# A change to a kernel

A Trainium2 kernel in raw Bass. Each change is traced through the code before it is run; then its result is given, and at the end why.

## The inputs

From the reference program:

~~~python
kernel_name = 'mk_seq_postln_d1_jaxref_r4_b46bf4'
~~~

The reference program's inputs, by name, type and shape:

~~~text
L0_attn_x: float32 [2, 2048, 256]
L0_attn_w_qkv: float32 [768, 256]
L0_attn_w_o: float32 [256, 256]
L0_attn_ln1_g: float32 [256]
L0_attn_ln1_b: float32 [256]
L0_attn_ln2_g: float32 [256]
L0_attn_ln2_b: float32 [256]
L0_attn_mlp_w1: float32 [1024, 256]
L0_attn_mlp_b1: float32 [1024]
L0_attn_mlp_w2: float32 [256, 1024]
L0_attn_mlp_b2: float32 [256]
L0_ffn_wqkv: float32 [2, 256, 1536]
L0_ffn_q_scale: float32 [2, 64]
L0_ffn_k_scale: float32 [2, 64]
L0_ffn_wo: float32 [2, 512, 256]
L0_ffn_ln_g: float32 [2, 256]
L0_ffn_ln_b: float32 [2, 256]
L0_ffn_w1: float32 [2, 256, 1364]
L0_ffn_b1: float32 [2, 1364]
L0_ffn_w2: float32 [2, 682, 256]
L0_ffn_b2: float32 [2, 256]
~~~

## The kernel

This version passes the check below. Parts that the changes do not touch are left out, as marked.

~~~python
from contextlib import ExitStack
import concourse.bass as bass
import numpy as np
from concourse import mybir
F32 = mybir.dt.float32
F32R = mybir.dt.float32r
I32 = mybir.dt.int32
ALU = mybir.AluOpType
ACT = mybir.ActivationFunctionType
AX = mybir.AxisListType
P = 128
B, SEQ, D = 2, 2048, 256
TOK = B * SEQ
NCH = TOK // P
# ... lines 15 to 19 left out
LAYERS = 2
EPS = 1e-5
# ... lines 22 to 65 left out
def a_keys(n):
    before, now = (n - 1) % 3, n % 3
    lo, hi = min(before, now), max(before, now)
    return slice(lo, hi + 1, hi - lo), (0 if now == lo else 1)
# ... lines 70 to 74 left out
def b_chunk(n):
    return 0 <= n < NCH
def b_batch_first(n):
    return n % (NCH // B) == 0
def b_out(n):
    return {NCH - 4: 1, NCH - 3: 2, NCH - 1: 4}.get(n, 5)
def b_slot(n):
    return 1 + n % 3
def b_twice(n):
# ... lines 84 to 91 stand in the diff
    return [(1, 2, 5), (3, 4, 6)][n][part] if n < 2 else 3 * n + (2, 1, 3)[part]
def b_steps():
    return range(B_FIRST, B_LAST)
def build(nc, io):
    x_state = nc.dram_tensor("x_state", ((LAYERS + 1) * TOK, D), F32, kind="Internal").ap()
    x_state_sh = nc.dram_tensor("x_state_sh", ((LAYERS + 1) * (TOK + P), P), F32, kind="Internal").ap()
    x_extra = nc.dram_tensor("x_extra", (LAYERS * NCH, 8, P), F32, kind="Internal").ap()
# ... lines 99 to 101 left out
    with ctx:
        def sbuf(name, shape, dt=F32, at=ctx):
            return at.enter_context(nc.sbuf_tensor(name, shape, dt))
        def sem(name):
            return ctx.enter_context(nc.semaphore(name))
        psum = ctx.enter_context(nc.psum_tensor("psum", [P, 8, 512], F32))
        bank = [psum[:, i, :] for i in range(8)]
        work = bank[0:3]
        scores = bank[3:5]
        probs_t = bank[5:7]
        heads_out = bank[7]
# ... lines 113 to 115 left out
        ident = sbuf("ident", [P, P])
# ... lines 117 to 129 left out
        g_mv = sbuf("g_mv", [P, 4, 2])
        g_ve = sbuf("g_ve", [P, 4])
# ... lines 132 to 138 left out
        h_hi, h_lo = b_h_hi[:, 0, :], b_h_lo[:, 0, :]
# ... lines 140 to 145 left out
        head_t, a_o = rope_in[:, 2:4, :].rearrange("p a d -> p (a d)"), mask[:]
        b_ctx = ExitStack()
        v_tok = [sbuf(f"v_tok{i}", [P, 512], at=b_ctx) for i in range(3)]
# ... lines 149 to 156 stand in the diff
        b_inv_t = sbuf("b_inv_t", [P, 512], at=b_ctx)
        b_o = sbuf("b_o", [P, 512], at=b_ctx)
        b_o_hi, b_o_lo = sbuf("b_o_hi", [P, 512], F32R, b_ctx), sbuf("b_o_lo", [P, 512], F32R, b_ctx)
        qk = [g_h32, g_z[:].rearrange("p (a c) d -> p a (c d)", a=2)]
        q_t_hi, q_t_lo = [sbuf(f"q_t_{h}", [P, 4, P], F32R, b_ctx) for h in ("hi", "lo")]
        k_t_lo = sbuf("k_t_lo", [P, 4, 4, P], F32R, b_ctx)
        sbuf("b_space", [P, 2576], at=b_ctx)
        squares = [sbuf("q_sq", [P, 2, 512], at=b_ctx), sbuf("k_sq", [P, 2, 512], at=b_ctx)]
# ... lines 165 to 169 left out
        b_ctx.close()
# ... lines 171 to 173 left out
        stats = sbuf("stats", [P, 6], at=a_ctx)
        mean_var = sbuf("mean_var", [P, 2], at=a_ctx)
        var_eps = sbuf("var_eps", [P, 1], at=a_ctx)
        rstd = sbuf("rstd", [P, 1], at=a_ctx)
# ... lines 178 to 210 left out
        SA = sems("a", """load0 load1 load2 load3 res0 res1 store0 store1 params phase_set
            ln_step ln_rstd z_ready xt_ready h32_ready h_hi h_lo
            projected v_copied qk_hi qk_lo stack_t kt_copied qt_copied
            scores_ready max_ready exp_ready pt_ready pt_copied select_ready pv_done head_copied
            out_steps o_ready o_hi o_lo y_ready""")
# ... lines 216 to 224 stand in the diff
        MB = sems("mb", mlp_names)
        def mlp_behind(layer):
            return (MLP_A, MA) if layer == 0 else (MLP_B, MB)
# ... lines 228 to 237 left out
        def sp_attention_a(sp):
# ... lines 239 to 244 left out
            def store(n):
                sp.wait_ge(S["y_ready"], n + 1)
                sp.dma_start(x_mid[n * P:n * P + P, :], y_out[:, n % 2, :]).then_inc(S[f"store{n % 2}"], 16)
            load(0)
            sp.dma_start(ident[:], io["ident"]).then_inc(consts_loaded, 16)
# ... lines 250 to 252 left out
            sp.dma_start(not_yet[:], io["not_yet"]).then_inc(S["params"], 16)
# ... lines 254 to 261 left out
            for s in range(A_FIRST, A_LAST):
                if a_chunk(s - 2):
                    store(s - 2)
                if a_chunk(s):
                    load_residual(s)
                if a_chunk(s + 3) and a_chunk(s + 3 + U):
                    sp.wait_ge(S["z_ready"], s + 4)
                    load(s + 3 + U)
                if s == 2 * U + 8:
                    for i in range(2):
                        sp.wait_ge(S[f"store{i}"], 16 + 16 * U)
                    sp_mlp(sp, MLP_A, MA, None, opening=True)
            for i in range(2):
                sp.wait_ge(S[f"store{i}"], 16 + 16 * (NCH // 2))
        def sp_attention(sp, layer, opening=False):
# ... lines 277 to 286 left out
            def store(n):
                sp.wait_ge(S["y_ready"], g0 + n + 1)
                sp.dma_start(x_mid[n * P:n * P + P, :], y_out[:, n % 2, :]).then_inc(S[f"store{n % 2}"], 16)
                sp.dma_start(x_mid_sh[n * P + 1:n * P + 1 + P, :], y_out[:, n % 2, P:D]).then_inc(S[f"store{n % 2}"], 16)
            def roll_values(n):
                sp.wait_ge(S["v_copied"], g0 + n + 1)
                if n >= 2:
                    sp.wait_ge(S["pv_done"], 2 * (g0 + n - 1) + 2)
                src, dst = v_tok[n % 3], v_roll[n % 2]
# ... lines 296 to 309 stand in the diff
                    sp.dma_start(t[:, :, 0, :].bitcast(F32), t[:, :, b_slot(n), :].bitcast(F32)).then_inc(S["kt_twice"], 16)
            if opening:
                load(0)
                load(1)
                sp.dma_start(rope_scale[:].rearrange("p a d -> p (a d)"), io["rope_scale"][layer * P:layer * P + P, :]).then_inc(
                    S["params"], 16)
                load(2)
                load(3)
                return
            load_mlp_weights(sp, io["w_mlp_b"][layer * P:layer * P + P, :], layer + 2)
            for s in range(-1, B_LAST):
# ... lines 321 to 335 stand in the diff
                    store(s - 2)
                if b_chunk(s):
                    load_residual(s)
# ... lines 339 to 342 left out
                if s == NCH - 3:
                    for i in range(2):
                        sp.wait_ge(S[f"store{i}"], 32 + layer * 32 * (NCH // 2) + 32 * U)
            for i in range(2):
                sp.wait_ge(S[f"store{i}"], 32 + (layer + 1) * 32 * (NCH // 2))
            sp.dma_start(x_mid_sh[SEQ:SEQ + 1, :], zero_row[0:1, 1, :]).then_inc(zero_rows_stored, 16)
        def sp_mlp(sp, c, S, layer, opening=False):
# ... lines 350 to 364 left out
            def store_sum(t_local, t):
                if c is MLP_B and layer + 1 < LAYERS:
                    sp.dma_start(token_rows(x_state, (layer + 1) * TOK + t_local * GT), g_new[:]).then_inc(S["store"], 16)
                    sp.dma_start(token_rows(x_state_sh, (layer + 1) * (TOK + P) + t_local * GT + 1, slice(0, P)),
                                 g_new[:, :, P:D]).then_inc(S["store"], 16)
            def store(t_local, t):
                sp.wait_ge(S["fin_ready"], t + 1)
                if c is MLP_A:
                    sp.dma_start(token_rows(x_state, t_local * GT), g_fin[:]).then_inc(S["store"], 16)
                    sp.dma_start(token_rows(x_state_sh, t_local * GT + 1, slice(0, P)), g_fin[:, :, P:D]).then_inc(S["store"], 16)
                    return
                sp.dma_start(token_rows(io["out"], t_local * GT), g_fin[:]).then_inc(S["out_store"], 16)
            base = 0 if layer is None else layer * NGRP
            if opening == "last":
                n = 32
                store(NGRP - 1, base + NGRP - 1)
                sp.wait_ge(S["store"], base * n + (n * NGRP + n))
                if c is MLP_B:
                    sp.wait_ge(S["out_store"], base * 16 + 16 * NGRP + 16)
# ... lines 384 to 386 left out
            if opening:
# ... lines 388 to 391 left out
                if c is MLP_A:
                    sp.dma_start(row_b2[:], io["b2_a"]).then_inc(S["params"], 16)
                else:
                    sp.dma_start(vec_b[:], io["vec_b"][layer * P:layer * P + P, :]).then_inc(S["params"], 16)
                    sp.dma_start(row_b2[:], io["b2_b"][layer * P:layer * P + P, :]).then_inc(S["params"], 16)
# ... lines 397 to 408 left out
            for t in range(NGRP):
# ... lines 410 to 414 left out
                if t == 3 and next_layer(layer) < LAYERS:
                    sp.wait_ge(S["store"], base * n + 2 * n)
# ... lines 417 to 421 left out
            if next_layer(layer) < LAYERS:
                sp.wait_ge(S["store"], base * n + n * NGRP)
                return
            else:
                for half in range(2):
                    sp.wait_ge(S["fin_ready"], base + NGRP + half)
                    sp.dma_start(token_rows(io["out"], (NGRP - 1) * GT + half * 2 * P, n=2 * P),
                                 g_fin[:, 2 * half:2 * half + 2, :]).then_inc(S["out_store"], 16)
            sp.wait_ge(S["out_store"], base * 16 + 16 * NGRP + 32)
        @block.sync
        def _(sp):
            for e in range(2):
                sp.sem_inc(SA[f"store{e}"], 16)
                sp.sem_inc(SB[f"store{e}"], 32)
            sp.sem_inc(MA["store"], 32)
            sp.sem_inc(MB["store"], 32)
            sp.sem_inc(MB["out_store"], 16)
# ... lines 439 to 449 left out
        def pe_attention_a(pe):
# ... lines 451 to 456 left out
            def transpose_z(m):
                pe.wait_ge(S["z_ready"], m + 1)
                if m > 0:
                    pe.wait_ge(S["h32_ready"], m)
                if a_chunk(m - 3):
                    pe.wait_ge(S["pt_copied"], 4 * (m - 3) + 3)
                for k in range(KD):
                    mm = nc.tensor.transpose(W2[:, k * P:k * P + P], z[:, k * P:k * P + P], ident[:])
                mm.then_inc(S["xt_ready"], 1)
# ... lines 466 to 470 left out
            def project_qk(n):
                if n == 0:
                    pe.wait_ge(wa_split, SPLIT)
                pe.wait_ge(S["h_hi"], n + 1)
                pe.wait_ge(S["h_lo"], n + 1)
# ... lines 476 to 502 left out
            def scores(n, r):
# ... lines 504 to 509 left out
                pair, now = a_keys(n)
# ... lines 511 to 548 left out
            def transpose_heads(n):
                pe.wait_ge(S["head_copied"], n + 1)
                pe.wait_ge(S["pt_copied"], min(4 * n + 6, 4 * NCH))
# ... lines 552 to 556 left out
            def transpose_o(n):
                pe.wait_ge(S["o_ready"], 2 * n + 2)
                pe.wait_ge(S["qt_copied"], 2 * min(n + 3, NCH))
                if n >= NCH - 2:
                    pe.wait_ge(MA["h32_ready"], KD)
# ... lines 562 to 564 left out
            def out_project(n):
                pe.wait_ge(S["o_hi"], n + 1)
                pe.wait_ge(S["o_lo"], n + 1)
                pe.wait_ge(S["pt_copied"], min(4 * n + 9, 4 * NCH))
# ... lines 569 to 606 left out
            pe.wait_ge(S["exp_ready"], 4 * NCH)
# ... lines 608 to 614 left out
        def pe_attention(pe, layer, opening=False):
# ... lines 616 to 623 left out
            def transpose_x(n):
# ... lines 625 to 629 left out
                if n == 3:
                    pe.wait_ge(S["h_lo"], g0 + 3)
# ... lines 632 to 636 left out
                for k in range(KD):
                    mm = nc.tensor.transpose(out[:, k * P:k * P + P], src[:, k * P:k * P + P], ident[:])
                mm.then_inc(S["xt_ready"], 1)
# ... lines 640 to 645 left out
            def project_q(n):
                if n == 0:
                    pe.wait_ge(wa_split, (layer + 2) * SPLIT)
                if n < 2:
                    pe.wait_ge(S["h_hi"], g0 + n + 1)
                    pe.wait_ge(S["h_lo"], g0 + n + 1)
# ... lines 652 to 654 left out
            def project_k(n):
                if n >= 2:
                    pe.wait_ge(S["h_hi"], g0 + n + 1)
                    pe.wait_ge(S["h_lo"], g0 + n + 1)
# ... lines 659 to 662 left out
            def project_v(n):
# ... lines 664 to 667 left out
                else:
                    pe.wait_ge(S["h_lo"], g0 + min(n + 2, NCH))
# ... lines 670 to 672 left out
            def transpose_rotated(n, i):
# ... lines 674 to 676 left out
                for t in range(4):
                    mm = nc.tensor.transpose(out[:, t * P:t * P + P], rot[i][:, t * P:t * P + P], ident[:])
                mm.then_inc(S["qk_t"], 1)
            def scores(n, r):
                i = 2 * (g0 + n) + r
                if r == 0:
                    pe.wait_ge(S["kt_copied"], g0 + n + 1)
                    pe.wait_ge(S["qt_copied"], g0 + n + 1)
                    if n > 0 and b_twice(n - 1):
                        pe.wait_ge(S["kt_twice"], 32 * (layer * (NCH // 3) + n // 3))
                if n > 0:
                    pe.wait_ge(S["pt_copied"], i - 1)
                if n > 2 and r == 0:
                    pe.wait_ge(S["y_ready"], g0 + n - 2)
                at = b_slot(n) if b_batch_first(n) else slice(b_slot(n) - 1, b_slot(n) + 1)
                for j in range(2):
                    t = 2 * r + j
                    outs = []
                    for b in range(2):
                        out = bank[4 + 2 * r + b][:, j * 256:j * 256 + 256].rearrange("p (a k) -> p a k", a=2)
                        outs.append(out[:, 1, :] if b_batch_first(n) else out)
# ... lines 698 to 702 left out
                mm.then_inc(S["scores_ready"], 1)
            def transpose_probs(n, r):
                i = 2 * (g0 + n) + r
                pe.wait_ge(S["exp_ready"], i + 1)
# ... lines 707 to 712 stand in the diff
                if r == 0:
                    pe.wait_ge(S["v_copied"], g0 + max(n + 1, 2))
                    if n > 0:
                        pe.wait_ge(S["o_scaled"], g0 + n)
# ... lines 717 to 723 stand in the diff
                    for of, probs_of in blocks:
                        for b in range(2):
                            rows, h = slice(64 * b, 64 * b + 64), 2 * t + b
# ... lines 727 to 729 left out
                mm.then_inc(S["pv_done"], 1)
            def spread_inverse(n):
# ... lines 732 to 737 left out
                for t in range(4):
                    mm = nc.tensor.transpose(W2[:, t * P:t * P + P], b_inv_wide[:, t * P:t * P + P], ident[:])
                mm.then_inc(S["inv_spread"], 1)
            def out_project(n):
# ... lines 742 to 745 left out
                elif n == NCH - 1:
                    pe.wait_ge(S["pt_copied"], 2 * (g0 + NCH) - 1)
                else:
                    pe.wait_ge(S["exp_ready"], 2 * (g0 + min(n + 2, NCH - 1)) + 1)
                pe.wait_ge(S["o_hi"], g0 + n + 1)
                pe.wait_ge(S["o_lo"], g0 + n + 1)
                for k in range(c.KO):
                    mm = product3(bank[b_out(n)][:, 0:D], b_o_hi[:, k * P:k * P + P], b_o_lo[:, k * P:k * P + P],
# ... lines 754 to 767 left out
            for s in b_steps():
# ... lines 769 to 775 left out
                if s == NCH + 1:
                    pe.wait_ge(S["pt_copied"], 2 * (g0 + NCH))
# ... lines 778 to 785 left out
                    project_q(s + 2)
                if b_chunk(s + 3) and s + 3 > 2:
                    transpose_x(s + 3)
                if s == 0:
# ... lines 790 to 795 stand in the diff
                    pe.wait_ge(S["kt_copied"], g0 + NCH)
                    pe.wait_ge(S["qt_copied"], g0 + NCH)
                    pe.wait_ge(S["y_ready"], g0 + NCH - 2)
                    pe_mlp(pe, MLP_B, MB, layer, opening="z")
# ... lines 800 to 813 left out
        def hidden_bank(c, f, part=0):
            return bank[c.TURNS[(2 * f + part if c.gated else f) % 6]]
        def z_bank(c, t, k):
            return bank[(c.FIRST_Z if t % NGRP == 0 else c.Z)[k]]
        B_LOWS = [("u_lo_dve", 1), ("u_lo_pool", 1), ("u_lo_dve", 2), ("u_lo_pool", 2), ("u_lo_pool", 3), ("u_lo_dve", 3)]
        def pe_mlp(pe, c, S, layer, opening=None):
# ... lines 820 to 823 left out
            y_banks = [[bank[i] for i in c.Y[0:2]], [bank[i] for i in c.Y[2:4]]]
            def transpose_z(t, banks):
                pe.wait_ge(S["z_ready"], t + 1)
                for k in range(KD):
                    for i in range(4):
                        mm = nc.tensor.transpose(bank[banks[k]][:, i * P:i * P + P], g_z[:, i, k * P:k * P + P], ident[:])
                mm.then_inc(S["xt_ready"], 1)
# ... lines 831 to 872 left out
            def group(t, more, steady=True, first=0):
                overlap = not more and next_layer(layer) < LAYERS
                if first == 0:
                    pe.wait_ge(S["h_hi"], t + 1)
                    pe.wait_ge(S["h_lo"], t + 1)
                    pe.wait_ge(S["h_lo_pool"], t + 1)
# ... lines 879 to 894 left out
            if opening is not None:
                if opening == 0:
                    pe.wait_ge(wm_split, SPLIT if layer is None else layer * SPLIT + 2 * SPLIT)
                    pe.wait_ge(S["h_hi"], base + 1)
                    pe.wait_ge(S["h_lo"], base + 1)
                    pe.wait_ge(S["h_lo_pool"], base + 1)
# ... lines 901 to 919 left out
        def split_low(eng, engine, raw, lo, hi, hi_done, done, cols, i, before):
            eng.wait_ge(hi_done, before * SPLIT + (i + 1))
            at = piece(cols, i)
            engine.tensor_tensor(lo[:, at], raw[:, at], hi[:, at].bitcast(F32), ALU.subtract).then_inc(done, 1)
        def dve_attention_a(v):
# ... lines 925 to 931 left out
            def layer_norm_stats(m):
                v.wait_ge(S[f"load{m % U}"], 16 * (m // U + 1))
                nc.vector.bn_stats(stats[:], x_of(m)).then_inc(S["ln_step"], 1)
                v.wait_ge(S["ln_step"], 3 * m + 1)
                nc.vector.bn_aggr(mean_var[:], stats[:]).then_inc(S["ln_step"], 1)
                v.wait_ge(S["ln_step"], 3 * m + 2)
                nc.vector.tensor_scalar_add(var_eps[:], mean_var[:, 1:2], EPS).then_inc(S["ln_step"], 1)
            def normalize(m):
                v.wait_ge(S["ln_rstd"], m + 1)
                if m > 0:
                    v.wait_ge(S["xt_ready"], m)
                nc.vector.tensor_scalar(z[:], x_of(m), mean_var[:, 0:1], rstd[:], ALU.subtract,
                                        ALU.mult).then_inc(S["z_ready"], 1)
            def gain_bias(m):
                if m == 0:
                    v.wait_ge(consts_loaded, 32)
                v.wait_ge(S["xt_ready"], m + 1)
                if m > 0:
                    v.wait_ge(S["h_lo"], m)
# ... lines 951 to 966 left out
            def maxima(i):
                n, r = a_round(i)
                s = psum[:, 4 + 2 * (i % 2):6 + 2 * (i % 2), :].rearrange("p b (j a k) -> p (b j) a k", j=2, a=2)
                now = a_keys(n)[1]
# ... lines 971 to 977 left out
                nc.vector.tensor_reduce(a_neg_max[:, n % 2, r, :], s[:, :, now, :], AX.X, ALU.min).then_inc(S["max_ready"], 1)
# ... lines 979 to 1028 left out
        def dve_attention(v, layer, opening=False):
# ... lines 1030 to 1033 left out
            def h_low(n):
                v.wait_ge(S["h_hi"], g0 + n + 1)
                nc.vector.tensor_tensor(b_h_lo[:, n % 2, :], W2[:, 0:D], b_h_hi[:, n % 2, :].bitcast(F32),
                                        ALU.subtract).then_inc(S["h_lo"], 1)
# ... lines 1038 to 1074 left out
            def maxima(n, r):
                i = 2 * (g0 + n) + r
                v.wait_ge(S["scores_ready"], i + 1)
                at = psum[:, 4 + 2 * r:6 + 2 * r, :].rearrange("p b (j k) -> p (b j) k", j=2)
                if b_batch_first(n):
                    nc.vector.copy_predicated(at[:, :, P:2 * P], not_yet[:].bitcast(I32).unsqueeze(1).to_broadcast([P, 4, P]),
                                              big[:].unsqueeze(2).to_broadcast([P, 4, P])).then_inc(S["max_ready"], 1)
                else:
                    nc.vector.copy_predicated(at[:, :, P + 1:2 * P],
                                              not_yet[:, 1:P].bitcast(I32).unsqueeze(1).to_broadcast([P, 4, P - 1]),
                                              at[:, :, 0:P - 1]).then_inc(S["max_ready"], 1)
                v.wait_ge(S["max_ready"], 2 * i + 1)
                nc.vector.tensor_reduce(neg_max[:, r, :], at[:, :, P + b_columns(n).start:2 * P], AX.X, ALU.min).then_inc(
                    S["max_ready"], 1)
            def invert_sums(n):
                v.wait_ge(S["exp_ready"], 2 * (g0 + n) + 2)
# ... lines 1091 to 1093 left out
            def scale_o(n):
                v.wait_ge(S["r_copied"], g0 + n + 1)
                v.wait_ge(S["pv_done"], 2 * (g0 + n) + 2)
# ... lines 1097 to 1104 left out
            def add_residual(n):
                v.wait_ge(S["wo_ready"], g0 + n + 1)
                v.wait_ge(S[f"res{n % 2}"], 16 * ((g0 + n) // 2 + 1))
                v.wait_ge(S[f"store{n % 2}"], 32 + 32 * ((g0 + n) // 2))
                nc.vector.tensor_tensor(y_out[:, n % 2, :], bank[b_out(n)][:, 0:D], x_res[:, n % 2, :], ALU.add).then_inc(S["y_ready"], 1)
            if opening == 1:
                v.wait_ge(S["h_hi"], g0 + 2)
                nc.vector.tensor_tensor(b_h_lo[:].rearrange("p n d -> p (n d)"), bank[mlp_behind(layer)[0].Z[0]][:],
                                        b_h_hi[:].rearrange("p n d -> p (n d)").bitcast(F32), ALU.subtract).then_inc(S["h_lo"], 2)
# ... lines 1114 to 1174 left out
        def rotate(engine, i, n, done):
            x = qk[i][:, n % 2, :].rearrange("p (h d) -> p h d", d=64)
            half = 32
            def table(a, lo, hi):
                return rope[:, a, lo:hi].unsqueeze(1).to_broadcast([P, 8, hi - lo])
# ... lines 1180 to 1187 left out
        def dve_mlp(v, c, S, layer, opening=None):
# ... lines 1189 to 1191 left out
                return g_in[slot][:, i, 0:2, :].rearrange("p a d -> p (a d)")
            def norm_stats(t, slot):
                v.wait_ge(S[f"load{slot}"], m_load_count(c, t, slot))
# ... lines 1195 to 1206 stand in the diff
                    ins = nc.vector.tensor_scalar(g_z[:, i, :], ln_in(slot, i), g_mv[:, i, 0:1],
                                                  g_rstd[:, i:i + 1], ALU.subtract, ALU.mult)
                ins.then_inc(S["z_ready"], 1)
            def gain_bias(t):
                v.wait_ge(S["xt_ready"], t + 1)
                for k in range(KD):
                    nc.vector.tensor_scalar(g_h32[:, k, :], z_bank(c, t, k)[:], vec[:, g0c + k:g0c + k + 1],
                                            vec[:, g0c + 2 + k:g0c + 3 + k], ALU.mult, ALU.add).then_inc(S["h32_ready"], 1)
            def h_low(t):
                v.wait_ge(S["h_hi"], t + 1)
                nc.vector.tensor_tensor(g_h_lo[:, 1, :], g_h32[:, 1, :], g_h_hi[:, 1, :].bitcast(F32),
                                        ALU.subtract).then_inc(S["h_lo"], 1)
# ... lines 1219 to 1238 left out
            def add_product(t, slot, half):
                if half == 0:
                    v.wait_ge(S["res_ready"], t + 1)
                    if c is MLP_B and next_layer(layer) < LAYERS:
                        v.wait_ge(S["store"], t * 32 + 32)
                v.wait_ge(S["y_ready"], t * 2 + (half + 1))
                for i in range(2 * half, 2 * half + 2):
                    y = bank[c.Y[i]]
# ... lines 1247 to 1253 left out
            def finish_stats(t, slot, at=slice(0, 4), more=0):
# ... lines 1255 to 1263 left out
                nc.vector.tensor_scalar_add(f_ve[:, at], f_mv[:, at, 1], EPS).then_inc(S["f_var"], 1)
            def finish(t, slot, at=slice(0, 4), more=0):
                if at.start == 0:
                    if c is MLP_A:
                        v.wait_ge(S["store"], t * 32 + 32)
                    else:
                        v.wait_ge(S["out_store"], t * 16 + 16)
# ... lines 1271 to 1323 left out
            if opening == 2:
                v.wait_ge(S["params"], 16 if layer is None else layer * 32 + 32)
# ... lines 1326 to 1350 left out
        def split_high(a, raw, hi, loaded, hi_done, cols, i, before):
            a.wait_ge(loaded, before * 16 + 16)
            at = piece(cols, i)
            nc.scalar.activation(hi[:, at], raw[:, at], ACT.Copy).then_inc(hi_done, 1)
        def act_attention_a(a):
            c, S = ATT_A, SA
            W0, W1, W2, O = bank[0], bank[1], bank[2], bank[3]
            def h_high(m):
                a.wait_ge(S["h32_ready"], m + 1)
                if m > 0:
                    a.wait_ge(S["projected"], 2 * m)
                nc.scalar.activation(h_hi, h32[:], ACT.Copy).then_inc(S["h_hi"], 1)
# ... lines 1363 to 1372 left out
            def copy_v(n):
                a.wait_ge(S["projected"], 2 * n + 2)
                if n >= VRING:
                    a.wait_ge(S["pv_done"], 4 * (n - VRING + 1) + 4)
                nc.scalar.activation(v_aug[:, n % VRING, :, 0:16], W1[:, 0:256].rearrange("p (h d) -> p h d", d=16),
                                     ACT.Copy).then_inc(S["v_copied"], 1)
            def copy_k_t(n, half):
                a.wait_ge(S["stack_t"], 4 * n + 2 * half + 1)
                if n >= 3:
                    a.wait_ge(S["scores_ready"], 4 * (n - 2) + 2 * half + 2)
                nc.scalar.activation(k_t[:, 4 * half:4 * half + 4, n % 3, :], W0[:].rearrange("p (t q) -> p t q", q=P),
                                     ACT.Copy).then_inc(S["kt_copied"], 1)
            def exponentials(i):
                n, r = a_round(i)
                a.wait_ge(S["max_ready"], 2 * i + 2)
                if i >= 2:
                    a.wait_ge(S["pt_ready"], i - 1)
                now = a_keys(n)[1]
                for k in range(4):
                    b, j = k // 2, k % 2
                    at = j * 256 + now * P
                    ins = nc.scalar.activation(a_probs[:, i % 2, k, :], bank[4 + 2 * (i % 2) + b][:, at:at + P], ACT.Exp,
                                               bias=a_neg_max[:, n % 2, r, k:k + 1], scale=-1.0)
                ins.then_inc(S["exp_ready"], 1)
            def copy_probs(i):
                r = i % 4
                a.wait_ge(S["pt_ready"], i + 1)
                if i >= 4:
                    a.wait_ge(S["pv_done"], i - 3)
                nc.scalar.activation(p_now[:, r, :, :].rearrange("p h q -> p (h q)"), W2[:], ACT.Copy).then_inc(S["pt_copied"], 1)
            def copy_heads(n):
                a.wait_ge(S["pv_done"], 4 * n + 4)
                if n > 0:
                    a.wait_ge(S["out_steps"], 3 * n - 2)
                nc.scalar.activation(head_t, O[:], ACT.Copy).then_inc(S["head_copied"], 1)
            def o_high(n):
# ... lines 1409 to 1411 left out
                nc.scalar.activation(a_o_hi, W1[:, 0:D], ACT.Copy).then_inc(S["o_hi"], 1)
# ... lines 1413 to 1440 left out
        def act_attention(a, layer, opening=False):
            c, S, g0 = ATT_B, SB, layer * NCH
            W0, W1, W2 = bank[0], bank[2], bank[1]
            early = [bank[i] for i in mlp_behind(layer)[0].Z]
            def h_high(n):
                a.wait_ge(S["xt_ready"], g0 + n + 1)
                a.wait_ge(S["projected"], 3 * g0 + b_projected(n - 2, 2))
                nc.scalar.activation(b_h_hi[:, n % 2, :], W2[:, 0:D], ACT.Copy).then_inc(S["h_hi"], 1)
            def copy_qk(n, i):
# ... lines 1450 to 1454 left out
                nc.scalar.activation(qk[i][:, n % 2, :], src[:], ACT.Copy)
                nc.scalar.activation(squares[i][:, n % 2, :], src[:], ACT.Square).then_inc(S[squared], 1)
            def copy_v(n):
# ... lines 1458 to 1464 stand in the diff
                if n >= 3:
                    a.wait_ge(S["scores_ready"], 2 * (g0 + n - 2) + 2)
                nc.scalar.activation(k_t_hi[:, :, b_slot(n), :], W1[:].rearrange("p (t q) -> p t q", q=P), ACT.Copy).then_inc(
                    S["kt_hi"], 1)
            def q_t_high(n):
                a.wait_ge(S["qk_t"], 2 * (g0 + n) + 2)
                if n >= 1:
                    a.wait_ge(S["scores_ready"], 2 * (g0 + n - 1) + 2)
                nc.scalar.activation(q_t_hi[:], W0[:].rearrange("p (t q) -> p t q", q=P), ACT.Copy).then_inc(S["qt_hi"], 1)
            def exponentials(n, r):
                i = 2 * (g0 + n) + r
# ... lines 1476 to 1483 stand in the diff
                        src = bank[4 + 2 * r + b][:, j * 256 + P + c0:j * 256 + 2 * P]
                        h = 4 * r + 2 * j + b
                        ins = nc.scalar.activation(b_probs[:, r, 2 * b + j, 1 + c0:1 + P], src, ACT.Exp,
                                                   bias=neg_max[:, r, 2 * b + j:2 * b + j + 1], scale=-1.0,
                                                   accum_out=row_sum[:, n % 2, h:h + 1])
                ins.then_inc(S["exp_ready"], 1)
            def copy_probs(n, r):
                i = 2 * (g0 + n) + r
                a.wait_ge(S["pt_ready"], i + 1)
                if n > 0:
# ... lines 1494 to 1499 stand in the diff
                    a.wait_ge(zero_rows_stored, layer * 32 + 16)
                if g0 + n > 0:
                    a.wait_ge(S["inv_spread"], g0 + n)
                nc.scalar.activation(b_inv_wide[:].rearrange("p (h d) -> p h d", d=64),
                                     b_inv[:].unsqueeze(2).to_broadcast([P, 8, 64]), ACT.Copy).then_inc(S["inv_wide"], 1)
            def copy_spread(n):
# ... lines 1506 to 1508 left out
                nc.scalar.activation(b_inv_t[:], W2[:], ACT.Copy).then_inc(S["r_copied"], 1)
            def o_high(n):
# ... lines 1511 to 1513 left out
                nc.scalar.activation(b_o_hi[:], b_o[:], ACT.Copy).then_inc(S["o_hi"], 1)
            if opening == 1:
                a.wait_ge(S["xt_ready"], g0 + 2)
                nc.scalar.activation(b_h_hi[:].rearrange("p n d -> p (n d)"), early[0][:], ACT.Copy).then_inc(S["h_hi"], 2)
# ... lines 1518 to 1529 left out
            for s in b_steps():
# ... lines 1531 to 1539 left out
                if b_chunk(s):
                    copy_probs(s, 0)
                if b_chunk(s + 2) and s + 2 > 1:
                    copy_qk(s + 2, 1)
# ... lines 1544 to 1549 stand in the diff
                    h_high(s + 3)
                if b_chunk(s + 1):
                    k_t_high(s + 1)
                    q_t_high(s + 1)
# ... lines 1554 to 1563 left out
        def act_mlp(a, c, S, layer, opening=False):
            vec, b0 = (vec_a, 8) if c is MLP_A else (vec_b, 10)
            def h_high(t):
                a.wait_ge(S["h32_ready"], t * KD + KD)
                nc.scalar.activation(g_h_hi[:], g_h32[:], ACT.Copy).then_inc(S["h_hi"], 1)
# ... lines 1569 to 1581 left out
            def high(t, f):
# ... lines 1583 to 1585 left out
                nc.scalar.activation(u_hi[0:r, f, :], src[f % RING][0:r, :], ACT.Copy).then_inc(S["u_hi"], 1)
# ... lines 1587 to 1614 left out
        def pool_attention_a(pool):
            S = SA
            def inverse_std(m):
                pool.wait_ge(S["ln_step"], 3 * m + 3)
                if m > 0:
                    pool.wait_ge(S["z_ready"], m)
                nc.gpsimd.tensor_tensor(rstd[:], var_eps[:], minus_half[:, 0:1], ALU.pow).then_inc(S["ln_rstd"], 1)
            def h_low(m):
                pool.wait_ge(S["h_hi"], m + 1)
                nc.gpsimd.tensor_tensor(h_lo, h32[:], h_hi.bitcast(F32), ALU.subtract).then_inc(S["h_lo"], 1)
            def select(i):
                r = i % 4
                pool.wait_ge(S["pt_copied"], i + 1)
                now, before = p_now[:, r, :, :], p_before[:, r, :, :]
                if not a_batch_first(i // 4):
                    nc.gpsimd.affine_select(before, now, [[0, 4], [-1, P]], ALU.is_ge, 0.0, base=-1, channel_multiplier=1)
                nc.gpsimd.affine_select(now, now, [[0, 4], [1, P]], ALU.is_ge, 0.0, base=0, channel_multiplier=-1).then_inc(
                    S["select_ready"], 1)
# ... lines 1633 to 1650 left out
        def pool_attention(pool, layer, opening=False):
            S, g0 = SB, layer * NCH
            def tables(n):
                pool.wait_ge(S[f"load{n % U}"], b_load_count(layer, n))
                if n == 0:
                    pool.wait_ge(S["params"], 16 + 16 * layer)
# ... lines 1657 to 1672 left out
                pool.wait_ge(S["norm2_ready"], g0 + n + 1)
                nc.gpsimd.tensor_tensor(rnorm[:], norm2c[:], minus_half[:], ALU.pow).then_inc(S["rnorm_ready"], 1)
            def select(n, r):
# ... lines 1676 to 1682 stand in the diff
                for n in range(2):
                    tables(n)
                    if n == 1:
# ... lines 1686 to 1704 left out
                    select(s, 1)
                if b_chunk(s + 2) and s + 2 > 1:
                    inverse_norms(s + 2)
# ... lines 1708 to 1714 stand in the diff
                nc.gpsimd.tensor_tensor(g_h_lo[:, 0, :], g_h32[:, 0, :], g_h_hi[:, 0, :].bitcast(F32),
                                        ALU.subtract).then_inc(S["h_lo_pool"], 1)
            def residual(t, slot, steady):
# ... lines 1718 to 1721 left out
                for i in range(2):
                    half = slice(i * P, i * P + P)
                    ins = nc.gpsimd.tensor_tensor(g_sum[slot][:, :, half], src[:, :, i, :],
                                                  row_b2[:, half].unsqueeze(1).to_broadcast([P, 4, P]), ALU.add)
# ... lines 1726 to 1733 left out
            def group(t, slot, more, before, steady, pieces):
# ... lines 1735 to 1747 left out
                elif more:
                    pool.wait_ge(S["z_ready"], t + 2)
# ... lines 1750 to 1752 left out
                if before and not overlap:
# ... lines 1754 to 1765 left out
            pool.wait_ge(S["params"], 16 if layer is None else layer * 32 + 32)
# ... lines 1767 to 1816 left out
    base = ((half + np.float32(0.4 * dim)) / np.float32(1.4 * dim)).astype(np.float32)
# ... lines 1818 to 1865 left out
~~~

## The check

Each version is built for the chip and then run in the instruction-level simulator with its race detector on. The run must end, and the outputs must be finite and agree with the reference within bounds. A version can fail by a data race, a semaphore race, a deadlock, NaN or inf, wrong values, a read of memory that it has not written, or a refusal by the build. The simulator fills memory that was never written with NaN and refuses most reads of bytes that still belong to an earlier tile.

## Change 1, to the kernel above

~~~diff
--- before.py
+++ after.py
@@ -84,8 +84,10 @@
     return n % 3 == 2
 def b_extras(layer, n):
     return layer * (NCH - B) + (n + 1) - (n // (NCH // B) + 1)
+def b_followed(n):
+    return b_chunk(n + 1) and not b_batch_first(n + 1)
 def b_rolls(layer, n):
-    return layer * ((NCH + 1 - n % 3) // 3) + n // 3 + 1
+    return sum(m % 3 == n % 3 and b_followed(m) for m in [*range(NCH)] * layer + [*range(n + 1)])
 def b_columns(n):
     return slice(0 if b_batch_first(n) else -1, P)
 def b_projected(n, part):
@@ -149,8 +151,9 @@
         v_roll = [sbuf(f"v_roll{i}", [P, 512], at=b_ctx) for i in range(2)]
         b_probs = sbuf("b_probs", [P, 2, 4, 1 + P], at=b_ctx)
         bp_now, bp_before = [sbuf(n, [P, 2, 4, P], at=b_ctx) for n in ("bp_now", "bp_before")]
+        extra_t = sbuf("extra_t", [8, P], at=b_ctx)
         k_t_hi = sbuf("k_t_hi", [P, 4, 4, P], F32R, b_ctx)
-        sbuf("p_space", [P, 504], at=b_ctx)
+        sbuf("p_space", [P, 376], at=b_ctx)
         neg_max = sbuf("neg_max", [P, 2, 4], at=b_ctx)
         row_sum = sbuf("row_sum", [P, 2, 8], at=b_ctx)
         b_inv, b_inv_wide = sbuf("b_inv", [P, 8], at=b_ctx), sbuf("b_inv_wide", [P, 512], at=b_ctx)
@@ -216,9 +219,9 @@
         SB = sems("b", """load0 load1 load2 load3 res0 res1 store0 store1 params
             xt_ready h_hi h_lo projected v_copied q_squared k_squared norm2_part norm2_ready rnorm_ready
             rope_ready q_parts k_parts q_rot k_rot qk_t kt_hi qt_hi kt_copied qt_copied
-            scores_ready max_ready exp_ready pt_ready pt_copied select_ready extra_saved extra0 extra1 roll0 roll1 roll2 kt_twice pv_done
+            scores_ready max_ready exp_ready pt_ready pt_copied select_ready extra_ready extra_copied extra_saved extra before_ready roll0 roll1 roll2 kt_twice pv_done
             inv_ready inv_wide inv_spread r_copied o_scaled o_hi o_lo wo_ready y_ready""")
-        mlp_names = """load0 load1 old0 old1 store out_store params stats var rstd z_ready xt_ready h32_ready h_hi h_lo h_lo_pool
+        mlp_names = """load0 load1 old0 old1 store out_store params stats rstd z_ready xt_ready h32_ready h_hi h_lo h_lo_pool
             in_ready gate_ready hid_ready u_hi u_lo_dve u_lo_pool y_ready y_added res_ready
             f_sum f_stats f_var f_rstd fin_ready"""
         MA = sems("ma", " ".join(n for n in mlp_names.split() if n not in ("hid_ready", "u_lo_pool", "out_store")))
@@ -296,14 +299,13 @@
                 sp.dma_start(dst[1:P, :], src[0:P - 1, :]).then_inc(S[f"roll{n % 3}"], 16)
                 sp.dma_start(dst[0:1, :], src[P - 1:P, :]).then_inc(S[f"roll{n % 3}"], 16)
             def save_extra(n):
-                sp.wait_ge(S["exp_ready"], 2 * (g0 + n) + 2)
-                sp.dma_start(x_extra[g0 + n].rearrange("k q -> q k"), b_probs[:, :, :, 0].rearrange("p r k -> p (r k)"),
-                             allow_slow_non_contiguous=True).then_inc(S["extra_saved"], 16)
-            def place_extra(n, r):
-                sp.wait_ge(S["select_ready"], 2 * (g0 + n) + r + 1)
+                sp.wait_ge(S["extra_copied"], b_extras(layer, n))
+                sp.dma_start(x_extra[g0 + n], extra_t[:]).then_inc(S["extra_saved"], 16)
+            def place_extra(n):
+                sp.wait_ge(S["before_ready"], 2 * b_extras(layer, n))
                 sp.wait_ge(S["extra_saved"], 16 * b_extras(layer, n))
-                sp.dma_start(bp_before[0:1, r, :, :].rearrange("o k q -> o (k q)"),
-                             x_extra[g0 + n, 4 * r:4 * r + 4, :].rearrange("k q -> (k q)").unsqueeze(0)).then_inc(S[f"extra{r}"], 16)
+                sp.dma_start(bp_before[0:1, :, :, :].rearrange("o r k q -> o (r k q)"),
+                             x_extra[g0 + n].rearrange("k q -> (k q)").unsqueeze(0)).then_inc(S["extra"], 16)
             def repeat_keys(n):
                 sp.wait_ge(S["kt_copied"], g0 + n + 1)
                 for t in (k_t_hi, k_t_lo):
@@ -321,15 +323,13 @@
                 if b_chunk(s + 5):
                     sp.wait_ge(S["rope_ready"], g0 + s + 2)
                     load(s + 5)
-                if 0 <= s < NCH - 1:
+                if b_chunk(s) and b_followed(s):
                     roll_values(s)
                 if b_chunk(s) and not b_batch_first(s):
                     save_extra(s)
-                    place_extra(s, 0)
+                    place_extra(s)
                 if s == NCH - 2:
                     sp_mlp(sp, MLP_B, MB, layer, opening=True)
-                if b_chunk(s) and not b_batch_first(s):
-                    place_extra(s, 1)
                 if b_chunk(s + 1) and b_twice(s + 1):
                     repeat_keys(s + 1)
                 if b_chunk(s - 2):
@@ -707,6 +707,10 @@
                 for k in range(4):
                     mm = nc.tensor.transpose(bank[4 + 2 * r][:, k * P:k * P + P], b_probs[:, r, k, 1:1 + P], ident[:])
                 mm.then_inc(S["pt_ready"], 1)
+            def transpose_extra(n):
+                pe.wait_ge(S["exp_ready"], 2 * (g0 + n) + 2)
+                nc.tensor.transpose(bank[7][0:8, 0:P], b_probs[:, :, :, 0].rearrange("p r k -> p (r k)"), ident[:]).then_inc(
+                    S["extra_ready"], 1)
             def values(n, r):
                 i = 2 * (g0 + n) + r
                 pe.wait_ge(S["select_ready"], i + 1)
@@ -717,7 +721,7 @@
                 blocks = [(v_tok[n % 3], bp_now)]
                 if not b_batch_first(n):
                     blocks.insert(0, (v_roll[(n - 1) % 2], bp_before))
-                    pe.wait_ge(S[f"extra{r}"], 16 * b_extras(layer, n))
+                    pe.wait_ge(S["extra"], 16 * b_extras(layer, n))
                     pe.wait_ge(S[f"roll{(n - 1) % 3}"], 32 * b_rolls(layer, n - 1))
                 for j in range(2):
                     t = 2 * r + j
@@ -790,6 +794,8 @@
                     transpose_probs(s, 0)
                 if s == NCH - 2:
                     out_project(s - 2)
+                if b_chunk(s) and not b_batch_first(s):
+                    transpose_extra(s)
                 if b_chunk(s):
                     transpose_probs(s, 1)
                 if s == NCH - 1:
@@ -1195,12 +1201,12 @@
                 for i in range(4):
                     ins = nc.vector.bn_stats(g_stats[:, i, :], ln_in(slot, i))
                 ins.then_inc(S["stats"], 1)
-                v.wait_ge(S["stats"], 2 * t + 1)
+                v.wait_ge(S["stats"], 3 * t + 1)
                 for i in range(4):
                     ins = nc.vector.bn_aggr(g_mv[:, i, :], g_stats[:, i, :])
                 ins.then_inc(S["stats"], 1)
-                v.wait_ge(S["stats"], 2 * t + 2)
-                nc.vector.tensor_scalar_add(g_ve[:], g_mv[:, :, 1], EPS).then_inc(S["var"], 1)
+                v.wait_ge(S["stats"], 3 * t + 2)
+                nc.vector.tensor_scalar_add(g_ve[:], g_mv[:, :, 1], EPS).then_inc(S["stats"], 1)
             def normalize(t, slot):
                 v.wait_ge(S["rstd"], t + 1)
                 for i in range(4):
@@ -1458,7 +1464,8 @@
                 a.wait_ge(S["projected"], 3 * g0 + b_projected(n, 2))
                 if n >= 3:
                     a.wait_ge(S["pv_done"], 2 * (g0 + n - 3) + 2)
-                    a.wait_ge(S[f"roll{n % 3}"], 32 * b_rolls(layer, n - 3))
+                    if b_followed(n - 3):
+                        a.wait_ge(S[f"roll{n % 3}"], 32 * b_rolls(layer, n - 3))
                 nc.scalar.activation(v_tok[n % 3][:], (early[0], bank[3], W2)[min(n, 2)][:], ACT.Copy).then_inc(S["v_copied"], 1)
             def k_t_high(n):
                 a.wait_ge(S["qk_t"], 2 * (g0 + n) + 1)
@@ -1476,8 +1483,6 @@
                 a.wait_ge(S["max_ready"], 2 * i + 2)
                 if n > 0:
                     a.wait_ge(S["pt_ready"], i - 1)
-                    if not b_batch_first(n - 1):
-                        a.wait_ge(S["extra_saved"], 16 * b_extras(layer, n - 1))
                 c0 = b_columns(n).start
                 for b in range(2):
                     for j in range(2):
@@ -1494,6 +1499,11 @@
                     a.wait_ge(S["pv_done"], i - 1)
                 nc.scalar.activation(bp_now[:, r, :, :].rearrange("p k q -> p (k q)"), bank[4 + 2 * r][:], ACT.Copy).then_inc(
                     S["pt_copied"], 1)
+            def copy_extra(n):
+                a.wait_ge(S["extra_ready"], b_extras(layer, n))
+                if b_extras(layer, n) > 1:
+                    a.wait_ge(S["extra_saved"], 16 * b_extras(layer, n) - 16)
+                nc.scalar.activation(extra_t[:], bank[7][0:8, 0:P], ACT.Copy).then_inc(S["extra_copied"], 1)
             def widen_inverse(n):
                 a.wait_ge(S["inv_ready"], g0 + n + 1)
                 if n == 0:
@@ -1544,6 +1554,8 @@
                     copy_qk(s + 2, 0)
                 if b_chunk(s - 1):
                     o_high(s - 1)
+                if b_chunk(s) and not b_batch_first(s):
+                    copy_extra(s)
                 if b_chunk(s):
                     copy_probs(s, 1)
                 if b_chunk(s + 3) and s + 3 > 3:
@@ -1676,7 +1688,8 @@
                 pool.wait_ge(S["pt_copied"], 2 * (g0 + n) + r + 1)
                 now, before = bp_now[:, r, :, :], bp_before[:, r, :, :]
                 if not b_batch_first(n):
-                    nc.gpsimd.affine_select(before, now, [[0, 4], [-1, P]], ALU.is_ge, 0.0, base=-1, channel_multiplier=1)
+                    nc.gpsimd.affine_select(before, now, [[0, 4], [-1, P]], ALU.is_ge, 0.0, base=-1, channel_multiplier=1).then_inc(
+                        S["before_ready"], 1)
                 nc.gpsimd.affine_select(now, now, [[0, 4], [1, P]], ALU.is_ge, 0.0, base=0, channel_multiplier=-1).then_inc(
                     S["select_ready"], 1)
             if opening:
@@ -1708,7 +1721,7 @@
             pool.wait_ge(S["y_ready"], g0 + NCH)
         def pool_mlp(pool, c, S, layer, opening=None):
             def inverse_std(t):
-                pool.wait_ge(S["var"], t + 1)
+                pool.wait_ge(S["stats"], 3 * t + 3)
                 nc.gpsimd.tensor_tensor(g_rstd[:], g_ve[:], minus_half[:, 0:4], ALU.pow).then_inc(S["rstd"], 1)
             def h_low(t):
                 pool.wait_ge(S["h_hi"], t + 1)
~~~

### Trace

1. Hunks in diff order.
 - `b_followed` is new and `b_rolls` becomes a count.
 - `extra_t` [8,128] is added, and `p_space` goes from 504 to 376 columns.
 - Semaphores: SB loses `extra0/extra1` and gains `extra_ready, extra_copied, extra, before_ready`; the MLP names lose `var`.
 - SP: `save_extra` reads `extra_t`, one `place_extra` covers both r, and rolls run only for followed chunks.
 - PE: `transpose_extra` goes into bank 7, and `values` waits on `extra`.
 - DVE: `stats` counts 3 per group.
 - ACT: the roll wait in `copy_v` becomes conditional, the `extra_saved` wait leaves `exponentials`, and `copy_extra` is added.
 - Pool: `before_ready` is added, and `inverse_std` waits on `stats`.

2. Rolls. NCH = 32 and batch-first chunks are 0 and 16, so `b_followed` is false at 15 and 31. For residue 0 the rolled chunks are 0,3,6,9,12,18,...,30. `b_rolls(0,12)` = 5 and `b_rolls(0,18)` = 6, with 32 increments per roll, matching two DMAs of 16. Layer 1 adds a full layer's followed chunks. In `values`, n-1 is always followed because the branch is under `not b_batch_first(n)`.

3. Does `copy_v(18)` overwrite `v_tok[0]` unsafely without a roll wait? Chunk 15 issues no roll, so its only reader is `values(15)`, and `pv_done >= 2*15+2` stays. `roll_values(17)` writes `v_roll[1]`, last filled by 13 and read by `values(14)`; its wait is `pv_done >= 2*16+2`. Closed.

4. Space and semaphores. `extra_t` costs 128*4 = 512 bytes per partition; `p_space` gives back 128*4 = 512. Everything from `neg_max` on keeps its address. `k_t_hi` moves 512 bytes into the former spacer. Which buffers of other phases overlay that spacer is in left-out lines. SB gains four names and loses two; MA and MB lose one each, so the total is unchanged.

5. Extra counts. `b_extras(0,1)` = 2-1 = 1, n=15 gives 15, n=17 gives 18-2 = 16, n=31 gives 30; layer 1 starts at 31. One `extra_ready`, one `extra_copied`, 16 `extra_saved`, 16 `extra` and two `before_ready` occur per non-first chunk. The waits `b_extras`, `16*b_extras` and `2*b_extras` all match.

6. `transpose_extra` operands. `b_probs[:, :, :, 0]` has strides 516 for r and 129 for k, and 4*129 = 516, so `(r k)` is one step of 129 with count 8. A [128,8] input against [128,128] `ident` gives [8,128], the slice `bank[7][0:8, 0:P]`, 512 bytes inside one bank. The Trainium skill's tensor-engine page gives transpose as `in.T @ identity` into PSUM, which fits. Column 0 was written for every partition by both rounds, since `c0` is -1 on these chunks and the wait is `exp_ready >= 2(g0+n)+2`.

7. Is bank 7 free? Scores with r=1 use banks 6 and 7; the exp wait puts the last read of bank 7, by `exponentials(n,1)`, first. `transpose_probs(n,1)` writes bank 6. `values` waits `v_copied` of at least 2, fitting output in bank 3, which chunk 1's V used; its output line is left out. The next bank 7 writer, `scores(n+1,1)`, waits `pt_copied >= 2(g0+n)+2`, thus `copy_probs(n,1)`, which follows `copy_extra(n)` on ACT. The skill's PSUM page calls the ScalarE queue strict FIFO, so the bank 7 read is issued ahead of the one that signals; the passing `copy_qk` likewise signals only the second of two activations. The MLP z opening waits on `kt_copied`, `qt_copied` and `y_ready`, which points at banks 0 and 2; the constants are left out.

8. Removed wait: can `exponentials(n,0)` overwrite column 0 while `transpose_extra(n-1)` reads it? The remaining wait `pt_ready >= i-1` = 2n-1 (layer 0) is met by `transpose_probs(n-1,0)`, which PE issues before `transpose_extra(n-1)`. So this wait alone does not order the pair.

9. Other order for that pair: `exponentials(n)` needs `max_ready`, so `scores(n)`, so `kt_copied` and `qt_copied` of n. ACT issues `k_t_high(s+1)` after `copy_extra(s)` in the same step, and `copy_extra(s)` waits `extra_ready`. With s = n-1, `transpose_extra(n-1)` has finished before the key copy that leads to these scores. The suspicion closes by that chain.

10. `extra_t` reuse: `copy_extra` waits `extra_saved >= 16*b_extras-16`, the completed DMA of the previous chunk. First trip: count 1, no wait and no earlier read. `save_extra` waits `extra_copied`. Row r*4+k of `x_extra` lands at `bp_before[0, r, k, :]`, the same order as before.

11. `bp_before`: one DMA writes row 0 of both halves after both selects, by `before_ready >= 2*b_extras`. Next writer `select(n+1,r)` waits `copy_probs(n+1,r)`, which waits `pv_done >= 2(n+1)+r-1`, thus `values(n,r)`, which waited on `extra`. No overlap.

12. Deadlock question: `values(n,0)` now needs `select(n,1)`. In PE order `transpose_probs(s,1)` follows `transpose_probs(s,0)` and `transpose_extra(s)` with no `values` printed between, so `values(s,0)` can only sit in the left-out lines after. `copy_probs(s,1)` needs `values(s-1,1)`, the projections of s+2 (k before q by `b_projected`, with `project_q(s+2)` ahead of the extra transpose) and `o_high(s-1)`, none of which needs `values(s,0)`. Some Pool lines between the two selects are left out.

13. SP at s=30 now waits for both selects before `sp_mlp(opening)`. Scores of 30 need `y_ready` of chunk 27, whose add needs the store of 25, already issued. Nothing printed makes `select(30,1)` wait on the opening loads.

14. `stats`: t=0 waits 1, 2, then Pool 3; t=1 waits 4, 5, 6. Three increments per group, all from DVE, each of the first two followed by its wait, so Pool's `3*t+3` can mean only the `g_ve` write. The printed `var` uses are all replaced.

15. Forecast: no fault stands. The riskiest access is the column-0 rewrite, closed by `copy_extra`'s `extra_ready` wait ahead of `k_t_high(s+1)`. The residue is the unseen overlay of the shifted `k_t_hi` and left-out Pool order. A pass is expected.

Verdict before the run: it passes the check (chance of passing: 80 in 100).

### Result

The version passed the check.

## Why change 1 passed

A near version failed with a data race:

~~~text
RaceCondition: Single-core race (core 0)
WRITE(v_roll1) without proper synchronization with prior op WRITE(v_roll1) that updates b_roll0 to 192, but this WRITE only waited on b_roll0 >= 160. Both are SDMA packets (numbered per (queue, engine) ring, over the whole run, in the order their producers registered them): prior is packets on HWDGE queue of SP (qSPDynamicHW) engines 0,1,2,3,4,5,6,7,8,9,10,11,12,13,14,15 (#315 on engine 0); current is packets on HWDGE queue of SP (qSPDynamicHW) engines 0,1,2,3,4,5,6,7,8,9,10,11,12,13,14,15 (#335 on engine 0): same ring (engine 0), but no packet from #315 up to (not including) #335 carries DMB  [cut]
[cut]
~~~

From that version to this one:

~~~diff
--- before.py
+++ after.py
@@ -85,6 +85,8 @@
 def b_extras(layer, n):
     return layer * (NCH - B) + (n + 1) - (n // (NCH // B) + 1)
+def b_followed(n):
+    return b_chunk(n + 1) and not b_batch_first(n + 1)
 def b_rolls(layer, n):
-    return layer * ((NCH + 1 - n % 3) // 3) + n // 3 + 1
+    return sum(m % 3 == n % 3 and b_followed(m) for m in [*range(NCH)] * layer + [*range(n + 1)])
 def b_columns(n):
     return slice(0 if b_batch_first(n) else -1, P)
@@ -322,5 +324,5 @@
                     sp.wait_ge(S["rope_ready"], g0 + s + 2)
                     load(s + 5)
-                if 0 <= s < NCH - 1:
+                if b_chunk(s) and b_followed(s):
                     roll_values(s)
                 if b_chunk(s) and not b_batch_first(s):
@@ -1463,5 +1465,6 @@
                 if n >= 3:
                     a.wait_ge(S["pv_done"], 2 * (g0 + n - 3) + 2)
-                    a.wait_ge(S[f"roll{n % 3}"], 32 * b_rolls(layer, n - 3))
+                    if b_followed(n - 3):
+                        a.wait_ge(S[f"roll{n % 3}"], 32 * b_rolls(layer, n - 3))
                 nc.scalar.activation(v_tok[n % 3][:], (early[0], bank[3], W2)[min(n, 2)][:], ACT.Copy).then_inc(S["v_copied"], 1)
             def k_t_high(n):
~~~

The easiest place to break is `v_roll[1]` at the batch edge. Chunk 16 is batch-first, so `values(16)` takes no `v_roll` block and never waits for a roll of chunk 15.

In the near version `if 0 <= s < NCH - 1:` still issued that roll. By the old formula `b_rolls(0, 15)` is 15 // 3 + 1 = 6, so roll0 reaches 192. `roll_values(17)` writes the same buffer, and its waits, `v_copied` and `pv_done >= 34`, carry no wait for 192. The highest roll0 wait behind it is 160, chunk 12's count, taken in `values(13)`. The message prints exactly 192 and 160; chunks 15 and 17 are inferred.

Here `if b_chunk(s) and b_followed(s):` drops the unread roll. `v_roll[1]` then goes from chunk 13 to 17, and `values(14)` waited for 13. The new `b_rolls` keeps the counts reachable, and the guard in `copy_v` only skips a wait for a roll that is no longer issued.

The deciding rule is the message's: the later write needs a wait on the earlier DMA's completion, or one that covers it, ring order alone not serving. The DMA page agrees. The page's strongly ordered semaphore writes might order the pair on a chip through later DMAs; not run. The kernel before the change had this roll too; likely `extra_saved`, then from a 128-row transfer, covered it. Now the save has 8 rows.

The trace in hindsight. The forecast was right. Step 3 decided it: "last filled by 13" is true only because chunk 15 no longer rolls, and the wait of 34 follows `values(14)`. It asked about `v_tok[0]`, though, and did not name the two DMA writes of `v_roll[1]` as the hazard; step 15 put the main risk at column 0 of `b_probs` instead. Steps 4, 7, 12 and 13 rested partly on left-out lines: the overlay of the moved `k_t_hi`, the output bank of `values`, the order on Pool. The pass settles those doubts for the simulator, not for the chip.

To carry over. When a change to DMA waits or shapes leaves a transfer whose result nobody reads, check that the next DMA write to that buffer still follows a wait on the transfer's completion, or one that covers it; if the transfer is dropped, recount every wait on its semaphore.
